# A change to a kernel

A Trainium2 kernel in raw Bass. Each change is traced through the code before it is run; then its result is given, and at the end why.

## The inputs

From the reference program:

~~~python
kernel_name = 'mk_cond_resid_d4_seqx_r4_2d7332'
~~~

The reference program's inputs, by name, type and shape:

~~~text
x: float32 [64, 64, 256]
cond_2048: float32 [64, 512]
L0_cond_q_weight: float32 [256, 256]
L0_cond_k_weight: float32 [256, 256]
L0_cond_v_weight: float32 [256, 256]
L0_cond_w_weight: float32 [256, 256]
L0_cond_u_weight: float32 [256, 256]
L1_cond_q_weight: float32 [256, 256]
L1_cond_k_weight: float32 [256, 256]
L1_cond_v_weight: float32 [256, 256]
L1_cond_w_weight: float32 [256, 256]
L1_cond_u_weight: float32 [256, 256]
L2_cond_W_in: float32 [1024, 256]
L2_cond_W_conv: float32 [512, 1, 4]
L2_cond_b_conv: float32 [512]
L2_cond_ln_g: float32 [512]
L2_cond_ln_b: float32 [512]
L2_cond_W_xproj: float32 [48, 512]
L2_cond_W_dt: float32 [16, 16]
L2_cond_b_dt: float32 [16]
L2_cond_A_log: float32 [16]
L2_cond_D: float32 [512]
L2_cond_W_out: float32 [256, 512]
L3_cond_W_in: float32 [1024, 256]
L3_cond_W_conv: float32 [512, 1, 4]
L3_cond_b_conv: float32 [512]
L3_cond_ln_g: float32 [512]
L3_cond_ln_b: float32 [512]
L3_cond_W_xproj: float32 [48, 512]
L3_cond_W_dt: float32 [16, 16]
L3_cond_b_dt: float32 [16]
L3_cond_A_log: float32 [16]
L3_cond_D: float32 [512]
L3_cond_W_out: float32 [256, 512]
~~~

## The kernel

This version passes the check below. Parts that the changes do not touch are left out, as marked.

~~~python
import math
import numpy as np
import concourse.bass as bass
from concourse import mybir
from contextlib import ExitStack
B, S, H, DI, N = 64, 64, 256, 512, 16
HEADS = 16
HD = H // HEADS
P = 128
GB = P // N
G = B // GB
TOK = GB * S
HC, DC = H // P, DI // P
# ... lines 14 to 38 left out
def cond_resid_kernel(nc, xT, condT, attw, win, wconv, chan, wxp, wdt, dtv, wout, dskip,
# ... lines 40 to 53 left out
    with es:
# ... lines 55 to 76 left out
        remain = sb("remain", [P, P])
# ... lines 78 to 185 left out
        (q_mm, k_mm, v_mm, q_r, k_r, v_r, vs_r) = [sem(n) for n in
            ("q_mm", "k_mm", "v_mm", "q_ready", "k_ready", "v_ready", "vscaled_ready")]
# ... lines 188 to 210 left out
        lm_mm, lr_mm = [sem(n) for n in ("ln_sum_mm", "ln_rstd_spread")]
        ld_late = sem("loaded_late")
        spr_in = sem("spread_loaded")
        hi_r, rem_r, mid_r, row_r = [sem(n) for n in ("stat_high_ready", "stat_rest_ready", "stat_middle_ready", "stat_rows_ready")]
# ... lines 215 to 232 left out
        key_bank = (6, 4)
# ... lines 234 to 448 left out
        def _(pl):
# ... lines 450 to 488 left out
            with pl.Fori(0, LAYERS) as l:
# ... lines 490 to 556 left out
                for h in range(2):
                    pl.wait_ge(row_r, l * (2 * G) + (2 * AT + 2 * G - 1 + h))
# ... lines 559 to 589 left out
        def _(act):
# ... lines 591 to 598 left out
            def weight_squares(l, ws=range(5)):
                act.wait_ge(w_in[l], 16)
                for w in ws:
                    act.activation(Wsq[l][:, w, :, :], Wl[l][:, w, :, :], ACT.Square).then_inc(wsq_r, 1)
            def dcoef_guess(l):
                act.wait_ge(dco_e, l * 2 + 2)
                act.activation(dlg[:, l, :], dsq[:, l, :], ACT.Ln, bias=eps[:, 1:2]).then_inc(dlg_r, 1)
                act.wait_ge(dlg_r, l + 1)
                act.activation(dco[:, l * 5:l * 5 + 5, :, :].rearrange("p w c b -> p (w c b)"), dlg[:, l, :], ACT.Exp,
                               scale=-0.5).then_inc(dco_g, 1)
            def mean(n, bank):
                act.wait_ge(lm_mm, n + 1)
                act.activation(high[:, :], PS[:, bank, 0:P], ACT.Copy).then_inc(hi_r, 1)
            def mean_middle(n):
                act.wait_ge(rem_r, n * 2 + 1)
                act.activation(middle[:, :], remain[:, :], ACT.Copy).then_inc(mid_r, 1)
            def deviation_high(n):
                act.wait_ge(rstd_r, n * 3 + 3)
                act.activation(high[:, :], rstd[:, :], ACT.Copy).then_inc(hi_r, 1)
            def deviation_middle(n):
                act.wait_ge(rem_r, n * 2 + 2)
                act.activation(middle[:, :], remain[:, :], ACT.Copy).then_inc(mid_r, 1)
            def squares(n):
                act.wait_ge(xm_r, n + 1)
                act.activation(sq[:, :, :], xm[:, :, :], ACT.Square).then_inc(sq_r, 1)
            def deviation(n, bank):
                act.wait_ge(var_r, n + 1)
                act.activation(rstd[:, :], PS[:, bank, 0:P], ACT.Ln, bias=eps[:, 0:1]).then_inc(rg_r, 1)
                act.wait_ge(rg_r, n * 2 + 1)
                act.activation(rstd[:, :], rstd[:, :], ACT.Exp, scale=-0.5).then_inc(rg_r, 1)
            def keys(n, c):
                act.wait_ge(k_mm, n * 2 + c + 1)
                for e in range(2):
                    act.activation(kz[:, c, e, :], PS[:, key_bank[c], :], ACT.Copy, scale=par[e]).then_inc(k_r, 1)
            def values(n, c):
                act.wait_ge(v_mm, n * 2 + c + 1)
                act.activation(vTd[:, c, :, :, :],
                               PS[:, 6, :].rearrange("p (b t) -> p b t", t=S).unsqueeze(2).broadcast_to([P, GB, 2, S]),
                               ACT.Copy).then_inc(v_r, 1)
            def turned(it, k):
                act.wait_ge(pt_mm, it * 8 + k + 1)
                if k >= 4:
                    act.wait_ge(av_mm, it * 8 + k - 3)
                act.activation(pT[:, k % 4, :, :].rearrange("p j q -> p (j q)"), PS[:, turn_bank[k], :], ACT.Copy).then_inc(pt_r, 1)
            def exponent(it, r):
                act.wait_ge(sub_r, it * 2 + r + 1)
                act.activation(ex[:, r, :, :], ex[:, r, :, :], ACT.Exp).then_inc(exp_r, 1)
            def by_parity(it, b2):
                act.wait_ge(vt_mm, it * 4 + b2 + 1)
                for e in range(2):
                    act.activation(vbd[:, 2 * b2:2 * b2 + 2, :, e, :].rearrange("p b h d -> p (b h) d"),
                                   PS[:, 5 + b2 % 2, :].rearrange("p (m e d) -> p m e d", e=2, d=HD)[:, :, e, :],
                                   ACT.Copy, scale=masks[:, 2 + e:3 + e]).then_inc(vbd_r, 1)
            def body(it, one, two):
                exponent(it, 0)
                for b2 in range(4):
                    by_parity(it, b2)
                if two:
                    mean(it + 2, 6)
                    mean_middle(it + 2)
                for k in range(4):
                    turned(it, k)
                if one:
                    keys(it + 1, 0)
                exponent(it, 1)
                if two:
                    squares(it + 2)
                if one:
                    keys(it + 1, 1)
                if two:
                    deviation(it + 2, 6)
                    deviation_high(it + 2)
                    deviation_middle(it + 2)
                if one:
                    values(it + 1, 0)
                for k in range(4, 8):
                    turned(it, k)
                if one:
                    values(it + 1, 1)
            mean(0, 6)
# ... lines 679 to 697 stand in the diff
            values(0, 1)
            weight_squares(1)
            for l in range(LAYERS):
                body(l * G, True, True)
                if l == 0:
                    dcoef_guess(1)
                with act.Fori(0, 2) as g2:
                    for u in range(2):
                        body(g2 * 2 + (l * G + 1 + u), True, True)
                for g in range(5, G):
                    it = l * G + g
                    body(it, it + 1 < AT, it + 2 < AT)
            act.wait_ge(x_done, LAYERS * G + 1)
            act.sem_inc(y_out[0], 16)
            act.sem_inc(y_out[1], 16)
            act.sem_inc(sg_st, 16)
            act.sem_inc(xf_st, 16)
            act.sem_inc(pick_st, PICK)
            act.sem_inc(tv_st, TV_STORES * 16)
            act.sem_inc(xq_st, 48)
            with act.Fori(0, LAYERS) as l:
                act.wait_ge(sw_in, l * (16 * SSM_LOADS) + 16 * SSM_LOADS)
                act.wait_ge(po_done, l * G + 1)
                alone(act)
                silu_set()
                act.activation(tA[:, :], dtp[:, 1:2], ACT.Tanh).then_inc(tA_r, 1)
                def tap(n, m):
                    act.wait_ge(xp_r, n * DC + m + 1)
                    act.activation(acc[:, m, :].rearrange("p (b t) -> p b t", t=S), xp[:, m, :, 3:3 + S], ACT.Identity,
                                   scale=Wc[:, m, 3:4], bias=Ch[:, m, 0:1]).then_inc(acc_r, 1)
                def conv_silu(n, m):
                    act.wait_ge(cv_r[2], n * DC + m + 1)
                    act.activation(zs[:, m, :], acc[:, m, :], ACT.Silu).then_inc(z_r, 1)
                def gate_silu(n, m):
                    act.wait_ge(sg_st, n * 16 + 16)
                    act.wait_ge(g_mm, n * DC + m + 1)
                    act.activation(sg[:, m, :], PS[:, m, :], ACT.Silu).then_inc(sg_r, 1)
                def mean(n):
                    act.wait_ge(zs_mm, n + 1)
                    act.activation(high[:, :], PS[:, 4, 0:P], ACT.Copy).then_inc(hi_r, 1)
                def mean_middle(n):
                    act.wait_ge(rem_r, n * 2 + (2 * AT + 1))
                    act.activation(middle[:, :], remain[:, :], ACT.Copy).then_inc(mid_r, 1)
                def std_high(n):
                    act.wait_ge(zr_r, n * 3 + 3)
                    act.activation(high[:, :], zr[:, :], ACT.Copy).then_inc(hi_r, 1)
                def std_middle(n):
                    act.wait_ge(rem_r, n * 2 + (2 * AT + 2))
                    act.activation(middle[:, :], remain[:, :], ACT.Copy).then_inc(mid_r, 1)
                def square(n, m):
                    act.wait_ge(zc_r, n * DC + m + 1)
                    act.activation(zq[:, m, :], z[:, m, :], ACT.Square).then_inc(zq_r, 1)
                def log_std(it, bank):
                    act.wait_ge(zv_mm, it + 1)
                    act.activation(zlg[:, :], PS[:, bank, 0:P], ACT.Ln, bias=eps[:, 0:1]).then_inc(zg_r, 1)
                    act.wait_ge(zg_r, it * 2 + 1)
                    act.activation(zr[:, :], zlg[:, :], ACT.Exp, scale=-0.5).then_inc(zg_r, 1)
                def shifted(it, m):
                    act.wait_ge(xg_r, it * DC + m + 1)
                    act.activation(z[:, m, :], z[:, m, :], ACT.Identity, bias=Ch[:, m, 2:3]).then_inc(xf_r, 1)
                def squared(it, m):
                    act.wait_ge(xf_r, it * DC + m + 1)
                    act.activation(zq[:, m, :], z[:, m, :], ACT.Square).then_inc(x2_r, 1)
                def decay_in(it):
                    act.wait_ge(xd_mm, it + 1)
                    act.activation(dts[:, :], PS[:, 6, 2 * P:3 * P], ACT.Copy).then_inc(dts_r, 1)
                def minus_c(it):
                    act.wait_ge(xw_mm, it + 1)
                    act.wait_ge(pick_st, it * PICK + PICK)
                    act.activation(Cn[:, :], PS[:, 6, P:2 * P], ACT.Copy, scale=-1.0).then_inc(C_r, 1)
                def decay_tanh(it, src):
                    act.wait_ge(dt2_mm, it + 1)
                    act.activation(dtt[:, :], src, ACT.Tanh, bias=dtp[:, 0:1]).then_inc(dtt_r, 1)
                def log_norm(it):
                    act.wait_ge(n2_r, it + 1)
                    act.activation(n4[:, :], n2[:, :], ACT.Ln).then_inc(ng_r, 1)
                    act.wait_ge(ng_r, it * 2 + 1)
                    act.activation(mn[:, :], n4[:, :], ACT.Exp, scale=-0.5).then_inc(ng_r, 1)
                def high_part(it, k, bank):
                    act.wait_ge(xq_st, it * 48 + 48)
# ... lines 778 to 782 left out
                def body(it, ahead):
# ... lines 784 to 812 left out
                    mean(it + 1)
# ... lines 814 to 830 left out
                mean(l * G)
# ... lines 832 to 898 left out
        def _(pe):
            def project(l, w, m, rhs, bank, done):
                for c in range(HC):
                    mm = pe.matmul(PS[:, bank, :], Wl[l][:, w, c, m * P:(m + 1) * P], rhs[:, c, :],
                                   start=(c == 0), stop=(c == HC - 1))
                mm.then_inc(done, 1)
            def dcoef(l, ws, bank, bank4):
                for w in ws:
                    pe.wait_ge(wsq_r, l * 5 + w + 1)
                    st = 0 if w < 3 else HC
                    for m in range(HC):
                        for c in range(HC):
                            mm = pe.matmul(PS[:, bank4 if w == 4 else bank, (w % 4) * P + m * B:(w % 4) * P + (m + 1) * B],
                                           Wsq[l][:, w, c, m * P:(m + 1) * P], condsq[:, st + c, :],
                                           start=(c == 0), stop=(c == HC - 1))
                    if w == 4:
                        mm.then_inc(dco_mm, 1)
# ... lines 916 to 925 left out
            def mean_sums(n, bank):
                pe.wait_ge(xs_r, n + 1)
                sums(xs, bank, lm_mm)
            def mean_spread(n, bank):
                pe.wait_ge(row_r, n * 2 + 1)
                spread_out(bank, rows3, mean_r)
            def square_sums(n, bank):
                pe.wait_ge(sq_r, n + 1)
                sums(sq, bank, var_r)
            def rstd_spread(n, bank):
                pe.wait_ge(row_r, n * 2 + 2)
                spread_out(bank, rows3, lr_mm)
            def scores(it, r):
                for b in range(4):
                    for c in range(HC):
                        for j in range(4):
                            bb = 4 * r + b
                            col = ((b // 2) * HC + c) * P
                            mm = pe.matmul(PS[(b % 2) * S:(b % 2 + 1) * S, j, col:col + P],
                                           qs[32 * j:32 * j + 32, c, bb * S:(bb + 1) * S],
                                           kz[32 * j:32 * j + 32, c, :, bb * S:(bb + 1) * S],
                                           start=True, stop=True)
                mm.then_inc(sc_mm, 1)
# ... lines 949 to 970 left out
            def outward_att(it, l, m):
                pe.wait_ge(av_r, it * 2 + 2)
                project(l, 3, m, av, turn_bank[m], w_mm)
            def body(it, l, par_n, before, one, two):
# ... lines 975 to 982 left out
                else:
                    dcoef(1, range(2), 4, 7)
                for b2 in (2, 3):
                    pe.wait_ge(vbd_r, it * 8 + 2 * b2 - 2)
                    turn_values(it, b2)
                pe.wait_ge(sub_r, it * 2 + 1)
                scores(it, 1)
                pe.wait_ge(vbd_r, it * 8 + 8)
                if two:
                    mean_sums(it + 2, 6)
                if before is None:
                    dcoef(1, range(2, 5), 4, 7)
                    pe.wait_ge(dco_e, LAYERS * 2)
                else:
                    pe.wait_ge(t1_r, it * 2 - 1)
                pe.wait_ge(pe_r, it * 2 + 1)
                turn(it, 0)
                if before is not None:
                    pe.wait_ge(t1_r, it * 2)
                turn(it, 1)
                if one is not None:
                    pe.wait_ge(xn_r, it + 2)
                    if two:
                        pe.wait_ge(rem_r, it * 2 + 5)
                    project(one, 1, 0, x1, 6, k_mm)
                pe.wait_ge(pn_r, it * 2 + 1)
                pe.wait_ge(pt_r, it * 8 + 1)
                turn(it, 2)
                pe.wait_ge(pt_r, it * 8 + 2)
                turn(it, 3)
                weigh(it, 0)
                if one is not None:
                    pe.wait_ge(pt_r, it * 8 + 3)
                    project(one, 1, 1, x1, 4, k_mm)
                if two:
                    pe.wait_ge(pt_r, it * 8 + 4)
                    mean_spread(it + 2, 7)
                if one is not None:
                    pe.wait_ge(k_r, it * 4 + 6)
                    project(one, 0, 0, x1, 6, q_mm)
                pe.wait_ge(sub_r, it * 2 + 2)
                pe.wait_ge(vs_r, it + 1)
                project(l, 4, 0, vsc, 2, u_mm)
                if two:
                    pe.wait_ge(q_r, it * 2 + 3)
                    square_sums(it + 2, 6)
                if one is not None:
                    if two:
                        pe.wait_ge(xm_r, it + 3)
                    else:
                        pe.wait_ge(pt_r, it * 8 + 4)
                    project(one, 0, 1, x1, 7, q_mm)
                for k in range(1, 4):
                    weigh(it, k)
                project(l, 4, 1, vsc, 3, u_mm)
                if one is not None:
                    pe.wait_ge(q_r, it * 2 + 4)
                if two:
                    rstd_spread(it + 2, 7)
                if one is not None:
                    project(one, 2, 0, x1, 6, v_mm)
                pe.wait_ge(pe_r, it * 2 + 2)
                if one is not None:
                    pe.wait_ge(k_r, it * 4 + 8)
                turn(it, 4)
                if two:
                    pe.wait_ge(xn_r, it + 3)
                turn(it, 5)
                if one is not None:
                    pe.wait_ge(t2_r, it * 2 + 2)
                    scores(it + 1, 0)
                pe.wait_ge(pn_r, it * 2 + 2)
                pe.wait_ge(pt_r, it * 8 + 5)
                turn(it, 6)
                pe.wait_ge(pt_r, it * 8 + 6)
                turn(it, 7)
                pe.wait_ge(av_r, it * 2 + 1)
                for k in range(4, 8):
                    weigh(it, k)
                if one is not None:
                    pe.wait_ge(v_r, it * 2 + 3)
                    project(one, 2, 1, x1, 6, v_mm)
            pe.wait_ge(cst, 5)
            pe.wait_ge(csq_r, 1)
# ... lines 1067 to 1093 stand in the diff
                body(l * G, l, 0, l - 1 if l else None, l, True)
                with pe.Fori(0, 2) as g2:
                    for u in range(2):
                        body(g2 * 2 + (l * G + 1 + u), l, 1 - u, l, l, True)
                for g in range(5, G):
                    it = l * G + g
                    body(it, l, it % 2, l, (it + 1) // G if it + 1 < AT else None, it + 2 < AT)
            for m in range(HC):
                outward_att(AT - 1, LAYERS - 1, m)
            pe.wait_ge(x_done, LAYERS * G + 1)
            pe.sem_inc(pe_yq, USED)
            pe.sem_inc(pe_w, W0)
            with pe.Fori(0, LAYERS) as l:
                pe.wait_ge(sw_in, l * (16 * SSM_LOADS) + 16 * SSM_LOADS)
                pe.wait_ge(po_done, l * G + 1)
                alone(pe)
                def into(n, g, m, done):
                    for c in range(HC):
                        mm = pe.matmul(PS[:, m % DC, :], Win[:, c, m * P:(m + 1) * P],
                                       X[:, ds(g, 1), c, :].rearrange("p a t -> p (a t)"), start=(c == 0), stop=(c == HC - 1))
                    mm.then_inc(done, 1)
                def gate_in(n, g, m):
                    pe.wait_ge(xp_r, n * DC + m + 1)
                    into(n, g, DC + m, g_mm)
                def summed(bank, m, weight, src):
                    for j in range(TT):
                        mm = pe.matmul(PS[LANE * j:LANE * (j + 1), bank, 0:P], weight, src[:, m, j * P:(j + 1) * P],
                                       start=(m == 0), stop=(m == DC - 1))
                    return mm
                def spread_out(bank, src, done):
                    for j in range(TT):
                        mm = pe.matmul(PS[:, bank, j * P:(j + 1) * P], spread[:, j, :], src[:, :], start=True, stop=True)
                    mm.then_inc(done, 1)
                def mean(n, m):
                    pe.wait_ge(z_r, n * DC + m + 1)
                    mm = summed(4, m, ones_d[:, 0:LANE], zs)
                    if m == DC - 1:
                        mm.then_inc(zs_mm, 1)
                def variance(it, m, bank):
                    pe.wait_ge(zq_r, it * DC + m + 1)
                    mm = summed(bank, m, ones_d[:, 0:LANE], zq)
                    if m == DC - 1:
                        mm.then_inc(zv_mm, 1)
                def project_part(it, part, done=None):
                    for m in range(DC):
                        pe.wait_ge(xf_r, it * DC + m + 1)
                        for j in range(TT):
                            mm = pe.matmul(PS[LANE * j:LANE * (j + 1), 6, part * P:(part + 1) * P], Wx[:, m, part * LANE:(part + 1) * LANE],
                                           z[:, m, j * P:(j + 1) * P], start=(m == 0), stop=(m == DC - 1))
                    if done:
                        mm.then_inc(done, 1)
                def norm(it, m):
                    pe.wait_ge(x2_r, it * DC + m + 1)
                    mm = summed(7, m, ones_n[:, :], zq)
                    if m == DC - 1:
                        mm.then_inc(nrm_mm, 1)
                def decay(it, dst):
                    pe.wait_ge(dts_r, it + 1)
                    pe.matmul(dst, Wdt[:, :], dts[:, :], start=True, stop=True).then_inc(dt2_mm, 1)
                def turn_x(it, k, bank):
                    for m in range(DC):
                        mm = pe.transpose(PS[:, bank, m * P:(m + 1) * P], z[:, m, k * P:(k + 1) * P], ident[:, :])
                    mm.then_inc(xt_mm, 1)
                def fold_b(it):
                    pe.wait_ge(rB_r, it + 1)
                    pe.matmul(PS[:, 7, 0:P], ident[:, :], rB[:, :], start=True, stop=False)
                    pe.wait_ge(eC_r, it + 1)
                    pe.matmul(PS[:, 7, 0:P], fold[:, :], eC[:, :], start=False, stop=True).then_inc(tok_mm, 1)
                def x_in_proj(it, g, m):
                    pe.wait_ge(xr1_r, it * TT + m + 1)
                    into(it + 1, g + 1, m, xr_mm)
                def turned_x(it, k):
                    pe.wait_ge(sg_r, (it + 1) * DC + k + 1)
                    turn_x(it, k, k)
                def body(it, g, ahead):
                    gate_in(it + 1, g + 1, 0)
                    variance(it, 0, 4)
                    variance(it, 1, 4)
                    variance(it, 2, 4)
                    variance(it, 3, 4)
                    x_in_proj(it, g, 3)
                    gate_in(it + 1, g + 1, 1)
                    pe.wait_ge(row_r, it * 2 + (2 * AT + 2))
# ... lines 1177 to 1195 left out
                    mean(it + 1, 0)
                    norm(it, 3)
                    mean(it + 1, 1)
                    mean(it + 1, 2)
                    mean(it + 1, 3)
# ... lines 1201 to 1204 left out
                    pe.wait_ge(row_r, it * 2 + (2 * AT + 3))
# ... lines 1206 to 1211 left out
                for m in range(DC):
                    mean(l * G, m)
                pe.wait_ge(row_r, l * (2 * G) + (2 * AT + 1))
# ... lines 1215 to 1223 left out
                def last_group(n):
                    it = l * G + G - 1
                    if n == 3:
                        pe.wait_ge(tv_s, it * 4)
                        pe.wait_ge(row_r, it * 2 + (2 * AT + 2))
# ... lines 1229 to 1345 left out
        def _(v):
# ... lines 1347 to 1365 left out
            def mean_rest(n, bank):
                v.wait_ge(hi_r, n * 2 + 1)
                v.scalar_tensor_tensor(out=remain[:, :], in0=high[:, :], scalar=below[0], in1=PS[:, bank, 0:P],
                                       op0=ALU.mult, op1=ALU.add).then_inc(rem_r, 1)
            def low_rows(k):
                v.wait_ge(mid_r, k + 1)
                v.scalar_tensor_tensor(out=rows3[:, :], in0=middle[:, :], scalar=below[1], in1=remain[:, :],
                                       op0=ALU.mult, op1=ALU.add).then_inc(row_r, 1)
            def deviation_rest(n):
                v.wait_ge(hi_r, n * 2 + 2)
                v.scalar_tensor_tensor(out=remain[:, :], in0=high[:, :], scalar=below[0], in1=rstd[:, :],
                                       op0=ALU.mult, op1=ALU.add).then_inc(rem_r, 1)
            def centred(n, bank):
                v.wait_ge(mean_r, n + 1)
                v.wait_ge(xn_r, n)
                v.tensor_tensor(xm[:, :, :], xs[:, :, :], PS[:, bank:bank + 1, :].broadcast_to([P, HC, TOK]),
                                ALU.subtract).then_inc(xm_r, 1)
            def inverse_dev(n, bank):
                v.wait_ge(rg_r, n * 2 + 2)
                root(rstd[:, :], PS[:, bank, 0:P], EPS_IN, rstd[:, :], vare[:, :], rstd_r, n * 3)
            def normed(n, half_n, bank):
                v.wait_ge(lr_mm, n + 1)
                v.tensor_tensor(xn[:, half_n, :, :], xm[:, :, :], PS[:, bank:bank + 1, :].broadcast_to([P, HC, TOK]),
                                ALU.mult).then_inc(xn_r, 1)
            def queries(n, l, g, c):
                v.wait_ge(q_mm, n * 2 + c + 1)
                v.tensor_tensor(tiled(qs[:, c, :]), tiled(PS[:, 6 + c, :]), of_layer(qk_t, l * HC + c, g),
                                ALU.mult).then_inc(q_r, 1)
# ... lines 1394 to 1452 left out
                v.scalar_tensor_tensor(out=all_dco(l), in0=dtm[:, :], scalar=1.5, in1=all_dco(l),
                                       op0=ALU.add, op1=ALU.mult).then_inc(dco_r, 1)
            def dco_tables(l):
                v.wait_ge(dco_r, l * 3 + 3)
                v.scalar_tensor_tensor(out=qk_t[:, l * HC:l * HC + HC, :], in0=dco[:, l * 5, :, :],
                                       scalar=float(HD) ** -0.5, in1=dco[:, l * 5 + 1, :, :],
                                       op0=ALU.mult, op1=ALU.mult).then_inc(tab_r, 1)
                v.tensor_tensor(vs_t[:, l * HC:l * HC + HC, :], dco[:, l * 5 + 2, :, :],
                                cond[:, HC:2 * HC, :], ALU.mult).then_inc(tab_r, 1)
                v.wait_ge(tab_r, l * 2 + 2)
            def demodulation(l):
                dco_step0(l)
                dco_step1(l)
                dco_step2(l)
                dco_tables(l)
            def demodulation_piece(l, n):
                if n == 0:
                    dco_step0(l)
                if n == 1:
                    dco_step1(l)
                if n == 2:
                    dco_step2(l)
                if n == 3:
                    dco_tables(l)
            def body(it, l, g, par_n, before, one, two):
                below_largest(it, 0)
                if two is not None:
                    styled(it + 2, two)
                if before:
                    weighted(it - 1, *before, 0)
                sums(it, 0)
                if before:
                    weighted(it - 1, *before, 1)
                else:
                    dcoef_sums(1, 4, 7)
                if two is not None:
                    mean_rest(it + 2, 6)
                largest(it, 1)
                if two is not None:
                    low_rows(it * 2 + 4)
                below_largest(it, 1)
                if before:
                    residual_att(it - 1, before[1])
                if two is not None:
                    centred(it + 2, 7)
                if one:
                    queries(it + 1, *one, 0)
                sums_of(it, 1)
                if two is not None:
                    inverse_dev(it + 2, 6)
                skipped(it, l, g, 0)
                if two is not None:
                    deviation_rest(it + 2)
                if one:
                    queries(it + 1, *one, 1)
                if two is not None:
                    low_rows(it * 2 + 5)
                early_probs(it, 1)
                if two is not None:
                    normed(it + 2, par_n, 7)
                skipped(it, l, g, 1)
                out_of(it, l, g, 0)
                if l == 0 and g in (2, 3, 4, 5):
                    demodulation_piece(1, g - 2)
                if one:
                    largest(it + 1, 0)
                out_of(it, l, g, 1)
            v.wait_ge(cond_in, 16)
            v.sem_inc(x_done, 1)
            v.wait_ge(x_in[0], 16)
            v.tensor_tensor(xs[:, :, :].rearrange("p c (b t) -> p c b t", t=S),
                            X[:, 0, :, :].rearrange("p c (b t) -> p c b t", t=S),
                            cond[:, 0:HC, 0:GB].unsqueeze(3).broadcast_to([P, HC, GB, S]), ALU.mult).then_inc(xs_r, 1)
            v.wait_ge(spr_in, 32)
            mean_rest(0, 6)
            low_rows(0)
            v.wait_ge(mean_r, 1)
            v.tensor_tensor(xm[:, :, :], xs[:, :, :], PS[:, 7:8, :].broadcast_to([P, HC, TOK]), ALU.subtract).then_inc(xm_r, 1)
            v.wait_ge(x_in[1], 16)
            styled(1, 1)
# ... lines 1533 to 1550 stand in the diff
            for l in range(LAYERS):
                body(l * G, l, 0, 0, (l - 1, G - 1) if l else None, (l, 1), 2)
                if l:
                    with v.Fori(0, 2) as g2:
                        for u in range(2):
                            body(g2 * 2 + (l * G + 1 + u), l, g2 * 2 + (1 + u), 1 - u, (l, g2 * 2 + u),
                                 (l, g2 * 2 + (2 + u)), g2 * 2 + (3 + u))
                for g in range(5 if l else 1, G):
                    it = l * G + g
                    body(it, l, g, it % 2, (l, g - 1), ((it + 1) // G, (it + 1) % G) if it + 1 < AT else None,
                         (it + 2) % G if it + 2 < AT else None)
            for c in range(HC):
                weighted(AT - 1, LAYERS - 1, G - 1, c)
            v.wait_ge(ld_late, 16 * 2)
            residual_att(AT - 1, G - 1)
            v.wait_ge(x_done, LAYERS * G + 1)
            v.sem_inc(po_done, 1)
            v.sem_inc(xr1_r, TT)
            v.sem_inc(yf_r, DC)
            v.sem_inc(dv_q, QW)
            v.sem_inc(ac_r, READY)
            v.sem_inc(dv_y, KEPT)
            with v.Fori(0, LAYERS) as l:
                v.wait_ge(po_done, l * G + 1)
                v.wait_ge(tA_r, l + 1)
                v.tensor_scalar(A01[:, :], tA[:, :], -0.01, None, ALU.mult).then_inc(A_r, 1)
                v.memset(xp[:, :, :, 0:3], 0.0).then_inc(A_r, 1)
                v.memset(eC[:, :], 0.0).then_inc(A_r, 1)
                v.wait_ge(A_r, l * 3 + 3)
                alone(v)
                def embed(n, g, m):
                    v.wait_ge(xr_mm, n * DC + m + 1)
                    v.tensor_tensor(xp[:, m, :, 3:3 + S], tiled(PS[:, m, :]), by_batch(cond, m, g), ALU.add).then_inc(xp_r, 1)
                def conv(n, j, m):
                    v.wait_ge(cv_r[j - 1] if j else acc_r, n * DC + m + 1)
                    v.scalar_tensor_tensor(out=tiled(acc[:, m, :]), in0=xp[:, m, :, j:j + S], scalar=Wc[:, m, j:j + 1],
                                           in1=tiled(acc[:, m, :]), op0=ALU.mult, op1=ALU.add).then_inc(cv_r[j], 1)
                def centred(n, m):
                    v.wait_ge(xf_st, n * 16 + 16)
                    v.wait_ge(zm_mm, n + 1)
                    v.tensor_tensor(z[:, m, :], zs[:, m, :], PS[:, 5, :], ALU.subtract).then_inc(zc_r, 1)
                def mean_rest(n):
                    v.wait_ge(hi_r, n * 2 + (2 * AT + 1))
                    v.scalar_tensor_tensor(out=remain[:, :], in0=high[:, :], scalar=below[0], in1=PS[:, 4, 0:P],
                                           op0=ALU.mult, op1=ALU.add).then_inc(rem_r, 1)
                def mean_rows(n):
                    v.wait_ge(mid_r, n * 2 + (2 * AT + 1))
                    v.scalar_tensor_tensor(out=rows3[:, :], in0=middle[:, :], scalar=below[1], in1=remain[:, :],
                                           op0=ALU.mult, op1=ALU.add).then_inc(row_r, 1)
                def std_rest(n):
                    v.wait_ge(hi_r, n * 2 + (2 * AT + 2))
                    v.scalar_tensor_tensor(out=remain[:, :], in0=high[:, :], scalar=below[0], in1=zr[:, :],
                                           op0=ALU.mult, op1=ALU.add).then_inc(rem_r, 1)
                def std_rows(n):
                    v.wait_ge(mid_r, n * 2 + (2 * AT + 2))
                    v.scalar_tensor_tensor(out=rows3[:, :], in0=middle[:, :], scalar=below[1], in1=remain[:, :],
                                           op0=ALU.mult, op1=ALU.add).then_inc(row_r, 1)
                def inverse_std(it, bank):
                    v.wait_ge(zv_mm, it + 1)
                    v.wait_ge(zg_r, it * 2 + 2)
                    root(zr[:, :], PS[:, bank, 0:P], EPS_IN, zr[:, :], zve[:, :], zr_r, it * 3)
                def gained(it, m, bank):
                    v.wait_ge(zb_mm, it + 1)
                    v.scalar_tensor_tensor(out=z[:, m, :], in0=z[:, m, :], scalar=Ch[:, m, 1:2], in1=PS[:, bank, :],
                                           op0=ALU.mult, op1=ALU.mult).then_inc(xg_r, 1)
                def norm_bound(it):
                    v.wait_ge(nrm_mm, it + 1)
                    v.tensor_scalar(n2[:, :], PS[:, 7, 0:P], 1.0, LEAST, ALU.min, ALU.max).then_inc(n2_r, 1)
                def decay(it):
                    v.wait_ge(dtt_r, it + 1)
                    v.wait_ge(pick_st, it * PICK + PICK)
                    alone(v)
                    v.tensor_scalar(am[:, :], dtt[:, :], A01[:, 0:1], 1.0, ALU.mult, ALU.add).then_inc(am_r, 1)
                def over_last(it):
                    v.wait_ge(am_r, it + 1)
                    v.reciprocal(rc[:, :], am[:, :]).then_inc(rc_r, 4)
                def inverse_norm(it):
                    v.wait_ge(n2_r, it + 1)
                    v.wait_ge(ng_r, it * 2 + 2)
                    root(mn[:, :], n2[:, :], 0.0, mn[:, :], n3[:, :], mn_r, it * 3)
# ... lines 1631 to 1657 left out
                def body(it, g, ahead):
# ... lines 1659 to 1686 left out
                    mean_rest(it + 1)
# ... lines 1688 to 1692 left out
                    centred(it + 1, 0)
                    centred(it + 1, 1)
                    centred(it + 1, 2)
                    centred(it + 1, 3)
# ... lines 1697 to 1737 left out
                mean_rest(l * G)
                mean_rows(l * G)
                for m in range(DC):
                    centred(l * G, m)
# ... lines 1742 to 1865 left out
~~~

## The check

Each version is built for the chip and then run in the instruction-level simulator with its race detector on. The run must end, and the outputs must be finite and agree with the reference within bounds. A version can fail by a data race, a semaphore race, a deadlock, NaN or inf, wrong values, a read of memory that it has not written, or a refusal by the build. The simulator fills memory that was never written with NaN and refuses most reads of bytes that still belong to an earlier tile.

## Change 1, to the kernel above

~~~diff
--- before.py
+++ after.py
@@ -679,19 +679,19 @@
             mean_middle(0)
             weight_squares(0, range(2))
             squares(0)
+            weight_squares(0, range(2, 5))
             deviation(0, 6)
             deviation_high(0)
             deviation_middle(0)
-            weight_squares(0, range(2, 5))
-            mean(1, 0)
+            mean(1, 5)
             mean_middle(1)
             squares(1)
             act.wait_ge(spr_in, 32)
             act.wait_ge(ld, 16)
             dcoef_guess(0)
             keys(0, 0)
+            deviation(1, 5)
             keys(0, 1)
-            deviation(1, 0)
             deviation_high(1)
             deviation_middle(1)
             values(0, 0)
@@ -1067,27 +1067,31 @@
             mean_sums(0, 6)
             pe.wait_ge(spr_in, 32)
             mean_spread(0, 7)
-            dcoef(0, range(2), 2, 3)
+            dcoef(0, range(1), 2, 3)
             square_sums(0, 6)
-            dcoef(0, range(2, 5), 2, 3)
+            dcoef(0, range(1, 3), 2, 3)
+            mean_sums(1, 5)
             rstd_spread(0, 7)
-            mean_sums(1, 0)
+            dcoef(0, range(3, 4), 2, 3)
             pe.wait_ge(ld, 16)
-            mean_spread(1, 1)
+            mean_spread(1, 4)
+            dcoef(0, range(4, 5), 2, 3)
             pe.wait_ge(xn_r, 1)
             x0 = xn[:, 0, :, :]
-            for m in range(HC):
-                project(0, 1, m, x0, key_bank[m], k_mm)
-            square_sums(1, 0)
+            project(0, 1, 0, x0, 6, k_mm)
+            square_sums(1, 5)
+            project(0, 1, 1, x0, 4, k_mm)
             pe.wait_ge(k_r, 2)
             for m in range(HC):
                 project(0, 0, m, x0, 6 + m, q_mm)
-            rstd_spread(1, 1)
+            pe.wait_ge(q_r, 1)
+            project(0, 2, 0, x0, 6, v_mm)
+            pe.wait_ge(k_r, 4)
+            rstd_spread(1, 4)
             pe.wait_ge(q_r, 2)
-            project(0, 2, 0, x0, 6, v_mm)
             pe.wait_ge(dco_e, 2)
+            scores(0, 0)
             pe.wait_ge(xn_r, 2)
-            scores(0, 0)
             pe.wait_ge(v_r, 1)
             project(0, 2, 1, x0, 6, v_mm)
             for l in range(LAYERS):
@@ -1533,18 +1537,20 @@
             inverse_dev(0, 6)
             deviation_rest(0)
             low_rows(1)
+            v.wait_ge(row_r, 2)
+            mean_rest(1, 5)
+            v.wait_ge(lr_mm, 1)
+            low_rows(2)
+            normed(0, 0, 7)
+            centred(1, 4)
             dcoef_sums(0, 2, 3)
-            normed(0, 0, 7)
-            mean_rest(1, 0)
-            low_rows(2)
-            centred(1, 1)
             demodulation(0)
             queries(0, 0, 0, 0)
+            inverse_dev(1, 5)
+            deviation_rest(1)
             queries(0, 0, 0, 1)
-            inverse_dev(1, 0)
-            deviation_rest(1)
             low_rows(3)
-            normed(1, 1, 1)
+            normed(1, 1, 4)
             largest(0, 0)
             v.wait_ge(x_in[2], 16)
             v.wait_ge(x_in[3], 16)
~~~

### Trace

1. The diff, hunk by hunk.
 - ACT: `weight_squares(0, range(2, 5))` moves ahead of `deviation(0, 6)`. Group 1's mean and deviation read bank 5 instead of 0. `deviation(1, 5)` moves between `keys(0, 0)` and `keys(0, 1)`.
 - PE: `dcoef(0, ...)` on banks 2 and 3 splits into w 0; 1-2; 3; 4. `mean_sums(1, 5)` now precedes `rstd_spread(0, 7)`. `mean_spread(1, 4)` and `rstd_spread(1, 4)` use bank 4. `square_sums(1, 5)` sits between the two key projections. New waits are `q_r` 1 and `k_r` 4. `scores(0, 0)` moves ahead of the `xn_r` 2 wait.
 - DVE: `mean_rest(1, 5)` and `low_rows(2)` move before `normed(0, 0, 7)`, behind new waits `row_r` 2 and `lr_mm` 1. `centred(1, 4)` comes before `dcoef_sums`. `inverse_dev(1, 5)` and `deviation_rest(1)` move between the two `queries`.

2. Counters. DVE alone increments `rem_r` (mean 0, dev 0, mean 1, dev 1 = 1..4) and `row_r` (low_rows 0..3 = 1..4). In the prologue ACT alone increments `hi_r` and `mid_r`, in the same order. The moves keep that order, so thresholds such as `n * 2 + 2` still name their own event. `k_r` gets two increments per half: 2 after `keys(0,0)`, 4 after `keys(0,1)`. `rg_r` reaches 2 for group 0 and 4 for group 1. No second incrementer appears in these prologue sequences.

3. Is `high` overwritten early? `mean(1, 5)` waits only for `lm_mm` 2, and `mean_sums(1, 5)` no longer stands behind `rstd_spread(0, 7)` with its `row_r` 2. DVE's `deviation_rest(0)` still reads `high`. ACT reaches `mean(1, 5)` only after `deviation_middle(0)` has passed `rem_r` 2, which is the completion of that read. Its queue is strict FIFO, so the write is later.

4. `middle` and `remain`. `mean_middle(1)` writes `middle`, which `low_rows(1)` reads. It waits for `rem_r` 3 from `mean_rest(1, 5)`, and DVE puts `v.wait_ge(row_r, 2)` before that instruction. The same wait protects `remain` from being overwritten while `low_rows(1)` reads it. ACT's `deviation_middle(0)` read is covered because `low_rows(1)` waited for `mid_r` 2.

5. `rows3`. `low_rows(2)` writes it while `rstd_spread(0, 7)` may be reading. The new `v.wait_ge(lr_mm, 1)` stands directly before it. Later `low_rows(3)` must follow `mean_spread(1, 4)`: `centred(1, 4)` has waited for `mean_r` 2. That same value implies `row_r` 3 was met, so `deviation_rest(1)` overwrites `remain` only after `low_rows(2)` completed, and `deviation_middle(1)`, behind `rem_r` 4, inherits the order for `middle`.

6. `xm`, `sq`, `rstd`. `centred(1, 4)` overwrites `xm` after `xn_r` 1, hence after `normed(0, 0, 7)` read it. The ACT read in `squares(0)` lies behind `sq_r` 1, `var_r` 1 and the whole rstd chain. `squares(1)` writes `sq` after ACT passed `var_r` 1 in `deviation(0, 6)`, so `square_sums(0, 6)` is done. `deviation(1, 5)` writes `rstd` after `var_r` 2, which follows `sq_r` 2, `xm_r` 2 and the earlier `deviation_rest(0)`. That last read was confirmed by `rem_r` 2 before `mid_r` 2, for which DVE waited. These accesses remain ordered.

7. Bank 5. PE writes the sums (`lm_mm` 2), ACT reads in `mean(1, 5)` (`hi_r` 3), then DVE reads in `mean_rest(1, 5)` (`rem_r` 3). PE writes again in `square_sums(1, 5)` after `sq_r` 2, and `squares(1)` follows `mean_middle(1)`, which waited for `rem_r` 3. ACT then reads under `var_r` 2, and DVE's `inverse_dev` waits for `rg_r` 4. The next bank user is `turn_values` in body(0), since `by_parity` reads `5 + b2 % 2`. PE waits for `xn_r` 2 before body(0), and that follows the final bank-5 read through the rstd and row chain. No two engines meet there.

8. Bank 4. `mean_spread(1, 4)` is read by `centred(1, 4)`. `project(0, 1, 1, x0, 4, k_mm)` overwrites it, with `square_sums(1, 5)` just ahead on PE; its `sq_r` 2 implies `xm_r` 2, the end of the DVE read. ACT `keys(0, 1)` reads bank 4 and gives `k_r` 4, for which PE waits before `rstd_spread(1, 4)`. `normed(1, 1, 4)` reads it and gives `xn_r` 2, before body(0)'s `dcoef(1, range(2), 4, 7)`.

9. Banks 6 and 7. k0 goes to 6 after `xn_r` 1, past `inverse_dev(0, 6)`. q0 goes to 6 after `k_r` 2. v0 goes to 6 after the new `q_r` 1, the completion of `queries` c=0. v1 waits for `v_r` 1. q1 goes to bank 7 after `xn_r` 1, so `normed(0, 0, 7)` is finished.

10. Scores moved before `xn_r` 2. They write banks 0..3. Banks 0 and 1 no longer hold group 1 statistics. Banks 2 and 3 hold dcoef results, read before `dco_e` 2, still waited for. Their inputs `qs` and `kz` have `q_r` 2 and `k_r` 4. The operands are complete.

11. The split dcoef. w 0..3 share bank 2 in disjoint columns, each group opened and closed before another, so a `first_mm` clear harms none; the Trainium skill's PSUM page says it clears written-bits, not data. `dco_mm` comes on w 4, and the TensorE page says matmuls complete in program order. No foreign matmul enters bank 2 or 3 in between.

12. Does a wait cycle exist? PE needs `wsq_r` 3 before `mean_sums(1, 5)`; ACT gives it after `squares(0)` without needing PE again. `xs_r` 2 comes from `styled(1, 1)`, ahead of `inverse_dev(0, 6)`. ACT then does deviation 0, DVE gives `row_r` 2, ACT `mean(1)` gives `hi_r` 3, PE gives `lr_mm` 1, DVE gives `row_r` 3 and `xn_r` 1, PE gives `mean_r` 2 and `dco_mm`, DVE gives `xm_r` 2 and then `dco_e`. ACT proceeds through `squares(1)`, the guess and `keys(0,0)`; PE has issued k0, `square_sums(1, 5)` and k1. q0 and q1 follow on `k_r` 2.

13. The tail of the prologue. DVE `queries` c=0 gives `q_r` 1; `inverse_dev(1)` needs `rg_r` 4 from ACT, available from `var_r` 2. ACT `keys(0,1)` needs `k_mm` 2, already issued. `hi_r` 4, `rem_r` 4, `mid_r` 4 and `row_r` 4 follow. DVE's `queries` c=1 needs only `q_mm` 2. PE emits `lr_mm` 2, DVE `normed(1)`. DVE `largest(0, 0)` comes after that and PE's scores do not wait for `xn_r` 2. The chain runs to its end.

14. Weighing. The `styled` body and lines 975-982 are unprinted, but the printed waits around them close their new neighbours. The riskiest new access is `low_rows(2)` writing `rows3` before `normed(0)`, closed by `v.wait_ge(lr_mm, 1)`; next is the bank 4 reuse, closed by `pe.wait_ge(k_r, 4)` and `sq_r` 2. Forecast: the version passes.

Verdict before the run: it passes the check (chance of passing: 91 in 100).

### Result

The version passed the check. It also gave the right result on a Trainium2 chip.

## Why change 1 passed

A near version failed with a data race:

~~~text
RaceCondition: Single-core race (core 0)
WRITE(remain) without proper synchronization with prior op READ(remain) which is DVE instruction #10, but this WRITE is only synchronized with DVE instructions through #9.
[cut]
~~~

From that version to this one:

~~~diff
--- before.py
+++ after.py
@@ -1538,5 +1538,7 @@
             deviation_rest(0)
             low_rows(1)
+            v.wait_ge(row_r, 2)
             mean_rest(1, 5)
+            v.wait_ge(lr_mm, 1)
             low_rows(2)
             normed(0, 0, 7)
~~~

The tightest place is the scratch chain on DVE. `low_rows(1)` reads `remain` and writes `rows3`. `mean_rest(1, 5)` then rewrites `remain`, and `low_rows(2)` rewrites `rows3`. Before the change, `normed(0, 0, 7)` stood ahead of both writes with its wait for `lr_mm` 1. `rstd_spread(0, 7)` gives that count only after `row_r` 2, so both buffers were free.

The change moves the two writes ahead of `normed`. `v.wait_ge(row_r, 2)` now proves that `low_rows(1)` has completed before `remain` is written. `v.wait_ge(lr_mm, 1)` proves that PE has read `rows3` before it is overwritten.

The near version lacks exactly these two lines. Its message names a write of `remain` after an unordered read by DVE instruction #10, with ordering only through #9. The likely pair is `mean_rest(1, 5)` against `low_rows(1)`, because `mid_r` 2 covers only the earlier `deviation_rest(0)`. The loss of the `lr_mm` wait alone was not run.

The deciding rule comes from the message: program order on DVE does not satisfy the checker, and a completed semaphore does. The VectorE skill page agrees for a same-engine read after a write. It states no such rule for this write after a read.

The trace in hindsight. The forecast was right. Step 4 decided it: `v.wait_ge(row_r, 2)` "protects `remain` from being overwritten", the very buffer of the near version's message. Step 5 closed `rows3` with `lr_mm` 1. Step 7 rested on the left-out body of `turn_values`, and steps 10 and 12 on that of `dcoef_sums`; step 14 names `styled` and lines 975-982 as unprinted. The pass settles for the checker that banks 4 and 5 and the reordered wait chain are sound there, and the chip run gave the right result.

To carry over. When a write to reused scratch is moved ahead of an instruction on the same engine, list the buffers which that instruction's wait had freed, and find for each a completion wait that now precedes the moved write, same-engine readers included.
